# A change to a kernel

A Trainium2 kernel in raw Bass. Each change is traced through the code before it is run; then its result is given, and at the end why.

## The inputs

From the reference program:

~~~python
kernel_name = 'mk_seq_preln_d4_jaxref_r8_82fd76'
~~~

The reference program's inputs, by name, type and shape:

~~~text
L0_attn_x: float32 [2, 1024, 256]
L0_attn_Wq: float32 [256, 256]
L0_attn_bq: float32 [256]
L0_attn_Wk: float32 [256, 256]
L0_attn_bk: float32 [256]
L0_attn_Wv: float32 [256, 256]
L0_attn_bv: float32 [256]
L0_attn_Wo: float32 [256, 256]
L0_attn_bo: float32 [256]
L0_ffn_in_gamma: float32 [256]
L0_ffn_in_beta: float32 [256]
L0_ffn_agg_w: float32 [256, 256]
L0_ffn_agg_b: float32 [256]
L0_ffn_pn_gamma: float32 [256]
L0_ffn_pn_beta: float32 [256]
L0_ffn_d1_w: float32 [256, 1024]
L0_ffn_d1_b: float32 [1024]
L0_ffn_d2_w: float32 [1024, 256]
L0_ffn_d2_b: float32 [256]
L0_ffn_bc_w: float32 [256, 256]
L0_ffn_bc_b: float32 [256]
L0_ffn_gate_w: float32 [256, 256]
L0_ffn_gate_b: float32 [256]
L0_ffn_out_gamma: float32 [256]
L0_ffn_out_beta: float32 [256]
L1_attn_Wq: bfloat16 [4, 256, 256]
L1_attn_bq: bfloat16 [4, 256]
L1_attn_Wk: bfloat16 [4, 256, 256]
L1_attn_bk: bfloat16 [4, 256]
L1_attn_Wv: bfloat16 [4, 256, 256]
L1_attn_bv: bfloat16 [4, 256]
L1_attn_Wo: bfloat16 [4, 256, 256]
L1_attn_bo: bfloat16 [4, 256]
L1_ffn_w_norm: float32 [256]
L1_ffn_w_router: float32 [256, 32]
L1_ffn_w_gate: float32 [32, 256, 176]
L1_ffn_w_up: float32 [32, 256, 176]
L1_ffn_w_down: float32 [32, 176, 256]
L1_ffn_sw_gate: float32 [256, 704]
L1_ffn_sw_up: float32 [256, 704]
L1_ffn_sw_down: float32 [704, 256]
L1_ffn_w_shared_gate: float32 [256, 1]
L2_attn_ln_w: float32 [256]
L2_attn_ln_b: float32 [256]
L2_attn_in_proj_w: float32 [1288, 256]
L2_attn_dt_bias: float32 [8]
L2_attn_A_log: float32 [8]
L2_attn_Dp: float32 [8]
L2_attn_norm_w: float32 [512]
L2_attn_out_proj_w: float32 [256, 512]
L2_attn_fc1_w: float32 [1024, 256]
L2_attn_fc1_b: float32 [1024]
L2_attn_fc2_w: float32 [256, 1024]
L2_attn_fc2_b: float32 [256]
L2_ffn_gate_w: float32 [8, 256]
L2_ffn_expert_gate: float32 [8, 176, 256]
L2_ffn_expert_up: float32 [8, 176, 256]
L2_ffn_expert_down: float32 [8, 256, 176]
L2_ffn_shared_gate: float32 [352, 256]
L2_ffn_shared_up: float32 [352, 256]
L2_ffn_shared_down: float32 [256, 352]
L3_attn_w_qkvz: float32 [8192, 256]
L3_attn_w_ba: float32 [64, 256]
L3_attn_conv_w: float32 [6144, 1, 4]
L3_attn_A_log: float32 [32]
L3_attn_dt_bias: float32 [32]
L3_attn_norm_weight: float32 [64]
L3_attn_w_out: float32 [256, 2048]
L3_ffn_w_gate_up: float32 [2048, 256]
L3_ffn_w_proj: float32 [256, 1024]
~~~

## The kernel

This version passes the check below. Parts that the changes do not touch are left out, as marked.

~~~python
import numpy as np
from contextlib import ExitStack
import concourse.bass as bass
from concourse import mybir
FIRST_STAGE, LAST_STAGE = 0, 7
F32 = mybir.dt.float32
# ... lines 7 to 12 stand in the diff
P = 128
B, S, H = 2, 1024, 256
T = B * S
NT = T // P
KC = H // P
BANK = 512
class Core:
    def __init__(self, nc, es, dram):
        self.nc, self.dram = nc, dram
        sb = lambda name, shape, dt=F32: es.enter_context(nc.sbuf_tensor(name, shape, dt))
# ... lines 23 to 25 left out
        self.ident = sb("ident", [P, P])
        self.ones = sb("ones", [P, P])
        self.eps = sb("eps", [P, 4])
        self.ps = es.enter_context(nc.psum_tensor("ps", [P, 8, BANK], F32))
class Phase:
    def __init__(self, core, tag):
        self.core, self.nc, self.tag, self.es, self.sems = core, core.nc, tag, ExitStack(), []
# ... lines 33 to 41 left out
    def sb(self, name, shape, dt=F32):
        return self.es.enter_context(self.nc.sbuf_tensor(f"{self.tag}_{name}", shape, dt))
    def sem(self, name):
        self.sems.append(self.nc.alloc_semaphore(f"{self.tag}_{name}"))
        return self.sems[-1]
    def block(self):
        return self.es.enter_context(self.nc.Block())
def load_and_constants(core):
    nc = core.nc
    with Phase(core, "init") as ph:
        loaded, filled, shaped = ph.sem("loaded"), ph.sem("filled"), ph.sem("shaped")
        block = ph.block()
        @block.sync
        def _(sp):
            sp.dma_start(core.x[:], core.dram["x"]).then_inc(loaded, 16)
            sp.wait_ge(loaded, 16)
        @block.gpsimd
        def _(pool):
            pool.memset(core.ident[:], 0.0).then_inc(filled, 1)
            pool.memset(core.ones[:], 1.0)
            for i, v in enumerate((1e-5, 1e-6, float(np.finfo(np.float32).eps), 1.0)):
                pool.memset(core.eps[:, i:i + 1], v)
            pool.wait_ge(filled, 1)
            pool.affine_select(out=core.ident[:], in_=core.ident[:], compare_op=ALU.not_equal, fill=1.0,
                               base=0, pattern=[[-1, P]], channel_multiplier=1).then_inc(shaped, 1)
            pool.wait_ge(shaped, 1)
def store(core):
    nc = core.nc
    with Phase(core, "out") as ph:
        stored = ph.sem("stored")
        block = ph.block()
        @block.sync
        def _(sp):
            sp.dma_start(core.dram["out"], core.x[:]).then_inc(stored, 16)
            sp.wait_ge(stored, 16)
def layer_norm(core, tag):
    nc = core.nc
    with Phase(core, tag) as ph:
# ... lines 80 to 83 left out
        stats_ready, mv_ready, std_ready, rstd_ready = (ph.sem(n) for n in ("stats", "mv", "std", "rstd"))
        h_ready, turned, copied = ph.sem("h"), ph.sem("turned"), ph.sem("copied")
        block = ph.block()
        @block.vector
        def _(dve):
            for t in range(NT):
                dve.bn_stats(stats[:, t, :], core.x[:, t, :]).then_inc(stats_ready, 1)
            for t in range(NT):
                dve.wait_ge(stats_ready, t + 1)
                dve.bn_aggr(mv[:, t, :], stats[:, t, :]).then_inc(mv_ready, 1)
            dve.wait_ge(std_ready, 1)
            dve.reciprocal(rstd[:], std[:]).then_inc(rstd_ready, 1)
            dve.wait_ge(rstd_ready, 1)
            for t in range(NT):
                dve.tensor_scalar(core.h[:, t, :], core.x[:, t, :], mv[:, t, 0:1], rstd[:, t:t + 1],
                                  ALU.subtract, ALU.mult).then_inc(h_ready, 1)
        @block.scalar
        def _(act):
            act.wait_ge(mv_ready, NT)
            act.activation(std[:], mv[:, :, 1], ACT.Sqrt, bias=core.eps[:, 0:1]).then_inc(std_ready, 1)
            for u in range(NT // 2):
                act.wait_ge(turned, u + 1)
                act.activation(core.hT[:, :, u * 2 * P:(u + 1) * 2 * P],
                               core.ps[:, u % 4, :].rearrange("p (k n) -> p k n", k=KC), ACT.Copy).then_inc(copied, 1)
        @block.tensor
        def _(pe):
            for u in range(NT // 2):
                if u >= 4:
                    pe.wait_ge(copied, u - 3)
                pe.wait_ge(h_ready, 2 * u + 2)
                for k in range(KC):
                    for j in range(2):
                        c = k * 2 * P + j * P
                        last = pe.transpose(core.ps[:, u % 4, c:c + P], core.h[:, 2 * u + j, k * P:(k + 1) * P],
                                            core.ident[:])
                last.then_inc(turned, 1)
# ... lines 120 to 123 left out
NQ = S // P
def attention0(core):
    nc, ps, hT, dram = core.nc, core.ps, core.hT, core.dram
    with Phase(core, "a0") as ph:
# ... lines 128 to 133 left out
        identb, pickb = ph.sb("identb", [P, P], BF16), ph.sb("pickb", [P, HF0 * PA0, P], BF16)
# ... lines 135 to 139 left out
        mx = ph.sb("mx", [P, B * NQ, 2, NH0])
        mrow = ph.sb("mrow", [P, B * NQ, NH0])
        negT = ph.sb("negT", [P, T], BF16)
        prob = ph.sb("prob", [P, 3, 2, BANK])
        tail = ph.sb("tail", [P, 4, BANK])
        rot = prob
# ... lines 146 to 148 left out
        names = ("const", "const2", "wload0", "wload1", "wvload", "zero", "idb", "proj", "rotd", "qr", "kr", "qb", "kzd", "vproj", "vd", "smax", "mxd", "mrw", "negd",
                 "mturn", "negt", "sc", "pr", "pv", "ocop", "osum", "rcp", "onrm", "yout", "xadd")
        (const, const2, wload0, wload1, wvload, zeroed, idb, proj, rotd, q_ready, k_ready, qb_ready, kz_ready, vproj, v_done, smax, mx_ready, mrow_ready,
         neg_ready, mturned, neg_turned, scores, probs, pv_done, o_copied, o_sum, rcp, o_norm, y_done, x_added) = (
            ph.sem(n) for n in names)
        block = ph.block()
# ... lines 155 to 157 left out
        spans = [(f, p, b, qt, part, sg) for f in range(HF0) for p in range(PA0) for b in range(B) for qt in range(NQ)
# ... lines 159 to 163 left out
        rounds = [(w, kt) for w, (f, b, qb, p) in enumerate(windows) for kt in range(4 * qb + 4)]
        last_kt = lambda w: 4 * windows[w][2] + 3
        first_col = lambda w, kt: max(kt * P - windows[w][2] * BANK, 0)
        NW, NR = len(windows), len(rounds)
        done = [2 * n + 2 for n in range(NR)]
        end_of = {w: max(n for n, (ww, _) in enumerate(rounds) if ww == w) for w in range(NW)}
        @block.sync
        def _(sp):
            sp.dma_start(wqk[:, 0], dram["a0_wqk"][:, 0]).then_inc(wload0, 16)
            for dst, name in ((bqk, "a0_bqk"), (cos, "a0_cos"), (sin, "a0_sin"), (par, "a0_par")):
                sp.dma_start(dst[:], dram[name]).then_inc(const, 16)
            sp.dma_start(wqk[:, 1], dram["a0_wqk"][:, 1]).then_inc(wload1, 16)
            sp.dma_start(wv[:], dram["a0_wv"]).then_inc(wvload, 16)
            for dst, name in ((bv, "a0_bv"), (strip, "a0_strip"), (pick, "a0_pick"), (wo, "a0_wo")):
                sp.dma_start(dst[:], dram[name]).then_inc(const2, 16)
        @block.gpsimd
        def _(pool):
# ... lines 181 to 185 left out
            pool.tensor_copy(identb[:], core.ident[:]).then_inc(idb, 1)
            pool.wait_ge(zeroed, 5)
            pool.affine_select(out=causal[:], in_=causal[:], compare_op=ALU.is_ge, fill=-1.0e30, base=0,
                               pattern=[[-1, P]], channel_multiplier=1).then_inc(idb, 1)
            pool.affine_select(out=causalT[:], in_=causalT[:], compare_op=ALU.is_ge, fill=-1.0e30, base=0,
                               pattern=[[1, P]], channel_multiplier=-1).then_inc(idb, 1)
            for n, (f, i, c) in enumerate(pairs):
                if n == NPF:
                    pool.wait_ge(const2, 16 * 4)
                    pool.tensor_copy(pickb[:], pick[:]).then_inc(idb, 1)
# ... lines 196 to 202 left out
        def _(pe):
# ... lines 204 to 230 left out
            pe.wait_ge(idb, 3)
            pe.wait_ge(rotd, 2 * NPF)
            for n, (f, p, b, qt, part, sg) in enumerate(spans):
# ... lines 234 to 244 left out
                if is_diag:
                    for j in range(2):
                        last = pe.matmul(ps[:, 2 * (n % 3) + j, k1 - k0 - P:k1 - k0], identb[:], causal[:], start=False, stop=True)
# ... lines 248 to 256 left out
            for w in range(4):
                for j in range(4):
                    last = pe.transpose(ps[:, w, j * P:(j + 1) * P], negm[:, 4 * w + j, :], core.ident[:])
                last.then_inc(mturned, 1)
            pe.wait_ge(idb, 4)
            pe.wait_ge(v_done, NVW)
            pe.wait_ge(neg_turned, 4)
            def score(n):
                w, kt = rounds[n]
# ... lines 266 to 285 left out
            def values(n):
                w, kt = rounds[n]
# ... lines 288 to 311 left out
            for t in range(NT):
                if t >= 8:
                    pe.wait_ge(x_added, t - 7)
# ... lines 315 to 317 left out
                last.then_inc(y_done, 1)
        def copy_out(act, w, n):
# ... lines 320 to 322 left out
            act.activation(oun[:, w % 2, :], ps[:, 6 + w % 2, :], ACT.Copy).then_inc(o_copied, 1)
        @block.scalar
        def _(act):
            act.wait_ge(const, 16 * 4)
            for n, (f, i, c) in enumerate(pairs):
                tok = slice(i * BANK, (i + 1) * BANK)
                if c == 0:
                    act.wait_ge(q_ready, n // 2 + 1)
                    act.activation(qbf[:, f, tok], q[:, f, tok], ACT.Copy).then_inc(qb_ready, 1)
# ... lines 332 to 338 left out
            for w in range(4):
                act.wait_ge(mturned, w + 1)
                act.activation(negT[:, w * BANK:(w + 1) * BANK], ps[:, w, :], ACT.Copy).then_inc(neg_turned, 1)
# ... lines 342 to 354 left out
        def _(dve):
# ... lines 356 to 404 left out
            for t in range(NT):
                dve.wait_ge(y_done, t + 1)
                dve.tensor_tensor(core.x[:, t, :], ps[:, t % 8, 0:H], core.x[:, t, :], ALU.add).then_inc(x_added, 1)
# ... lines 408 to 437 left out
class Chain:
    def __init__(self, eng, sem, base=0):
        self.eng, self.sem, self.base, self.n = eng, sem, base, 0
    def link(self, ins):
        self.n += 1
        ins.then_inc(self.sem, 1)
        self.eng.wait_ge(self.sem, self.base + self.n)
# ... lines 445 to 447 left out
def thought0(core):
    nc, ps, hT, dram = core.nc, core.ps, core.hT, core.dram
    with Phase(core, "f0") as ph:
# ... lines 451 to 464 left out
        (load, g_done, gated, summed, squared, var_sum, std_ready, t_ready, lin, a_ready, gelu, dlin, rep_ready, bc_done,
         bc_ready, dve_own, pool_own, o_ready, stat, aggr, so_ready, norm, load_first, sig, biased) = (ph.sem(n) for n in (
             "load", "g_done", "gated", "summed", "squared", "var_sum", "std", "t", "lin", "a", "gelu", "dlin", "rep", "bc_done",
             "bc", "dve", "pool", "o", "stat", "aggr", "so", "norm", "load_first", "sig", "biased"))
        block = ph.block()
        HALF = NT // B
# ... lines 471 to 473 left out
        both = lambda v: v.unsqueeze(2).broadcast_to([P, v.shape[1], B])
        over = lambda v: v.unsqueeze(1).broadcast_to([P, KC, B])
        @block.sync
        def _(sp):
            for dst, name in ((cols, "f0_cols"), (agg, "f0_agg"), (gate_w, "f0_gate_w")):
                sp.dma_start(dst[:], dram[name]).then_inc(load_first, 16)
            for dst, name in ((d1, "f0_d1"), (d2, "f0_d2"), (bc, "f0_bc"), (bc_b, "f0_bc_b"), (gate_b, "f0_row_gate_b"), (out_g, "f0_row_g"), (out_b, "f0_row_b")):
                src = dram[name]
                if name.startswith("f0_row"):
                    src = src.broadcast_to([P, H])
                sp.dma_start(dst[:], src).then_inc(load, 16)
# ... lines 485 to 538 left out
        def _(act):
            def gate_copy(s, j):
                act.wait_ge(g_done, 4 * s + j + 1)
                act.activation(gate[:, bass.ds(4 * s + j, 1), :].rearrange("p o n -> p (o n)"), ps[:, j, 0:H],
                               ACT.Copy).then_inc(gated, 1)
# ... lines 544 to 554 left out
            for c in range(4):
                if c == 1:
                    act.wait_ge(bc_done, 1)
                    act.activation(bcast[:], chain.rearrange("p (b n) -> p b n", b=B), ACT.Copy).then_inc(bc_ready, 1)
# ... lines 559 to 565 left out
        def _(dve):
# ... lines 567 to 607 left out
            def moments_own(b):
                for n in range(b * HALF, (b + 1) * HALF):
                    i = n - b * HALF
                    if i < ON_POOL:
                        dve.wait_ge(o_ready, b * ON_POOL + i + 1)
# ... lines 613 to 636 left out
        def _(pool):
# ... lines 638 to 645 left out
            for b in range(B):
                for n in range(b * HALF, b * HALF + ON_POOL):
                    pool.wait_ge(sig, n // 4 + 1)
                    own.link(pool.tensor_tensor(o[:, n, :], gate[:, n, :], bcast[:, b, :], ALU.mult))
                    pool.tensor_tensor(o[:, n, :], o[:, n, :], core.h[:, n, :], ALU.add).then_inc(o_ready, 1)
# ... lines 651 to 654 left out
def layout_thought0(a):
    g = lambda n: a["L0_ffn_" + n]
    cols = np.zeros((P, 16 + MC0), np.float32)
    for i, n in enumerate(("in_gamma", "in_beta", "pn_gamma", "pn_beta", "agg_b", "d2_b")):
# ... lines 659 to 665 left out
QB = BANK // P
def attention1(core):
    nc, ps, hT, dram = core.nc, core.ps, core.hT, core.dram
    with Phase(core, "a1") as ph:
        w16, b16 = ph.sb("w16", [P, LAYERS1, 4, KC, H], BF16), ph.sb("b16", [P, LAYERS1, 4, KC], BF16)
        w, bias = ph.sb("w", [P, 4, KC, H]), ph.sb("bias", [P, 4, KC])
        wqk, wvo = ph.sb("wqk", [P, KC, H]), ph.sb("wvo", [P, KC, H + 1])
        bvo, bqk, bqbk = ph.sb("bvo", [P, 2, KC]), ph.sb("bqk", [P, KC]), ph.sb("bqbk", [P, 1])
        qT, other = ph.sb("qT", [P, KC, T]), ph.sb("other", [P, KC, T])
        v, rowc = ph.sb("v", [P, NT, H]), ph.sb("rowc", [P, NT])
        prob = ph.sb("prob", [P, 2, S])
# ... lines 677 to 685 stand in the diff
        flow = ((hT, other), (other, hT))
        QBLOCKS = [(m, tb) for tb in range(T // BANK) for m in range(KC)]
        NV = len(QBLOCKS)
        SPAN = 1.0 / 16.0
        @block.sync
        def _(sp):
            sp.dma_start(b16[:, 0:LAYERS1], dram["a1_b"]).then_inc(load0, 16)
            sp.dma_start(w16[:, 0], dram["a1_w"][:, 0]).then_inc(load0, 16)
            sp.dma_start(w16[:, 1:LAYERS1], dram["a1_w"][:, 1:]).then_inc(load, 16)
            ternary.transfers(sp)
        @block.tensor
        def _(pe):
            def prepare(l):
                pe.wait_ge(w_ready, 2 * l + 2)
                for n, (left, right, done) in enumerate(((0, 1, wqk_done), (2, 3, wvo_done))):
# ... lines 701 to 705 left out
                for n, (left, right) in enumerate(((3, 2), (1, 0), (0, 1))):
# ... lines 707 to 709 left out
                                      start=(k == 0), stop=(k == KC - 1))
                for k in range(KC):
                    last = pe.matmul(ps[:, 2, 3 * KC:3 * KC + 1], bias[:, 0, k:k + 1].broadcast_to([P, P]), bias[:, 1, k:k + 1],
                                     start=(k == 0), stop=(k == KC - 1))
# ... lines 714 to 720 stand in the diff
                    for kt in range(NQ):
                        last = pe.matmul(ps[:, 6 + m, :], v[:, b * NQ + kt, m * P:(m + 1) * P], probT[:, blk % 2, kt, :],
                                         start=(kt == 0), stop=(kt == NQ - 1))
                    last.then_inc(o_done, 1)
            def layer(l, xT):
                pe.wait_ge(wqk_ready, l + 1)
                for n, (m, tb) in enumerate(QBLOCKS):
# ... lines 728 to 733 left out
                    if m == 0 and tb == T // BANK - 1 and l > 0:
                        pe.wait_ge(o_ready, 8 * l)
# ... lines 736 to 748 left out
                for n in range(NT + 1):
                    if n < NT:
                        b = n // NQ
                        if n >= 2:
                            pe.wait_ge(p_ready, NT * l + n - 1)
                        for half in range(2):
                            for k in range(KC):
                                last = pe.matmul(ps[:, 2 * (n % 2) + half, :], qT[:, k, n * P:(n + 1) * P],
                                                 xT[:, k, b * S + half * BANK:b * S + (half + 1) * BANK],
                                                 start=(k == 0), stop=(k == KC - 1))
                        last.then_inc(s_done, 1)
                    if n > QB and n % QB == 1:
                        weighted(l, n // QB - 1)
                    if n >= 1:
                        r = n - 1
                        pe.wait_ge(pn_ready, NT * l + r + 1)
# ... lines 765 to 779 stand in the diff
            for u in range(NT // 2):
                if u >= 4:
                    pe.wait_ge(x_added, u - 3)
                for j in range(2):
                    t = 2 * u + j
                    for m in range(KC):
# ... lines 786 to 791 stand in the diff
                act.wait_ge(wqk_done, l + 1)
                act.activation(wqk[:], ps[:, 0, :].rearrange("p (m n) -> p m n", m=KC), ACT.Copy).then_inc(wqk_ready, 1)
            def output(l, s, blk):
                for m in range(KC):
# ... lines 796 to 801 stand in the diff
                    act.wait_ge(q_done, NV * l + n + 1)
                    act.activation(qT[:, m, tb * BANK:(tb + 1) * BANK], ps[:, n % 4, :], ACT.Identity,
                                   bias=bqk[:, m:m + 1]).then_inc(q_ready, 1)
                if l + 1 < LAYERS1:
                    act.activation(w[:], w16[:, l + 1], ACT.Copy).then_inc(w_ready, 1)
                    act.activation(bias[:], b16[:, l + 1], ACT.Copy).then_inc(w_ready, 1)
                for n in range(NT):
                    act.wait_ge(nb_ready, NT * l + n + 1)
                    if n >= 2:
                        act.wait_ge(turned, 2 * NT * l + 2 * n - 2)
                    act.activation(prob[:, n % 2, :], ps[:, 2 * (n % 2):2 * (n % 2) + 2, :].rearrange("p a n -> p (a n)"),
                                   ACT.Exp, bias=nbias[:, n % 2:n % 2 + 1], scale=SPAN,
# ... lines 814 to 819 stand in the diff
            act.wait_ge(load0, 32)
            act.activation(w[:], w16[:, 0], ACT.Copy).then_inc(w_ready, 1)
            act.activation(bias[:], b16[:, 0], ACT.Copy).then_inc(w_ready, 1)
            product(0)
            act.wait_ge(load, 16)
# ... lines 825 to 827 left out
        def _(dve):
# ... lines 829 to 836 left out
            def layer(l, s):
                own = Chain(dve, own_dve, LINKS * NT * l)
                dve.wait_ge(vec_ready, l + 1)
                for t in range(NT):
                    dve.wait_ge(v_done, NT * l + t + 1)
                    dve.tensor_scalar(rowc[:, t:t + 1], ps[:, 4 + t % 2, H:H + 1], bqbk[:, 0:1], None, ALU.add)
                    dve.tensor_copy(v[:, t, :], ps[:, 4 + t % 2, 0:H]).then_inc(v_ready, 1)
                def transposed(r):
                    blk, q = r // QB, r % QB
                    for half in range(2):
# ... lines 847 to 854 stand in the diff
                    dve.wait_ge(s_done, NT * l + n + 1)
                    own.link(dve.tensor_reduce(top, ps[:, 2 * (n % 2):2 * (n % 2) + 2, :].rearrange("p a n -> p (a n)"), AX.X, ALU.max))
                    own.link(dve.tensor_scalar(top, top, row, -SPAN, ALU.add, ALU.mult))
                    dve.scalar_tensor_tensor(out=neg, in0=row, scalar=SPAN, in1=top, op0=ALU.mult, op1=ALU.add).then_inc(nb_ready, 1)
                    if n >= 1:
                        transposed(n - 1)
                    dve.wait_ge(p_ready, NT * l + n + 1)
                    own.link(dve.reciprocal(rinv[:, n % 2:n % 2 + 1], rs[:, n % 2:n % 2 + 1]))
                    dve.tensor_scalar(prob[:, n % 2, :], prob[:, n % 2, :], rinv[:, n % 2:n % 2 + 1], None,
                                      ALU.mult).then_inc(pn_ready, 1)
# ... lines 865 to 873 left out
            for u in range(NT // 2):
                dve.wait_ge(y_done, u + 1)
                xs = core.x[:, 2 * u:2 * u + 2, :]
                dve.tensor_tensor(xs, ps[:, u % 4, :].rearrange("p (t n) -> p t n", t=2), xs, ALU.add).then_inc(x_added, 1)
# ... lines 878 to 902 left out
def shared_rows(pe, core, blocks, sgu, sd, hid, gu, hid_ready, down, x_added):
    ps, hT = core.ps, core.hT
    for b, tb in enumerate(blocks):
# ... lines 906 to 915 left out
        for j in range(4):
            if b >= 1 and j % 2 == 0:
                pe.wait_ge(x_added, 4 * b + j - 2)
# ... lines 919 to 930 left out
def route1(core, rows_in, wv, gidx, sgu, sd, sgate, wgu, wd):
    nc, ps, hT, dram, x1 = core.nc, core.ps, core.hT, core.dram, core.h
    with Phase(core, "r1") as ph:
        wn, wr = ph.sb("wn", [P, H]), ph.sb("wr", [P, KC, E1 + 1])
        before, base = ph.sb("before", [P, P]), ph.sb("base", [P, E1])
# ... lines 936 to 941 left out
        prob, left = ph.sb("prob", [P, NT, pad]), ph.sb("left", [P, NT, pad])
# ... lines 943 to 949 left out
        (load, zeroed, zero_put, consts, x_h, ss_ready, std_ready, x1_ready, turned, hT_ready, logit, ex_in, ex_ready,
         own_dve, mask_ready, counted, routed, scattered, gu, silu_ready, hid_ready, down, x_added, sg_ready, groups) = (
            ph.sem(n) for n in ("load", "zeroed", "zero_put", "consts", "x_h", "ss", "std", "x1", "turned", "hT", "logit", "ex_in",
                                "ex", "own_dve", "mask", "counted", "routed", "scattered", "gu", "silu", "hid", "down",
                                "x_added", "sg", "groups"))
        block = ph.block()
        NTB = T // BANK
        HALF = NT // 2
# ... lines 958 to 960 left out
        def _(sp):
            sp.dma_start(wn[:], dram["m1_wn"].broadcast_to([P, H])).then_inc(load, 16)
            for dst, name in ((wr, "m1_wr"), (sgu, "m1_sgu"), (sd, "m1_sd")):
                sp.dma_start(dst[:], dram[name]).then_inc(load, 16)
            sp.wait_ge(zeroed, 1)
            for i in range(4):
                sp.dma_start(rows_in.rearrange("(p r) n -> p (r n)", p=P)[:, i * 2048:(i + 1) * 2048],
                             zero[:]).then_inc(zero_put, 16)
            for g in range(2):
                sp.dma_start(wgu[:, g], dram["m1_wgu"][g].rearrange("p e k n -> p (e k n)")).then_inc(groups, 16)
                sp.dma_start(wd[:, g], dram["m1_wd"][g].rearrange("p e k n -> p (e k n)")).then_inc(groups, 16)
            sp.wait_ge(groups, 16 * 4)
        @block.gpsimd
        def _(pool):
            pool.memset(zero[:], 0.0).then_inc(zeroed, 1)
            pool.memset(before[:], 1.0).then_inc(consts, 1)
            pool.memset(prob[:], 2.0).then_inc(consts, 1)
# ... lines 978 to 996 left out
        def _(act):
# ... lines 998 to 1001 left out
            for u in range(NT // 2):
                act.wait_ge(turned, u + 1)
                act.activation(hT[:, :, u * 2 * P:(u + 1) * 2 * P], ps[:, u % 4, :].rearrange("p (k n) -> p k n", k=KC),
                               ACT.Copy).then_inc(hT_ready, 1)
# ... lines 1006 to 1012 left out
        def _(pe):
            for u in range(NT // 2):
# ... lines 1015 to 1017 left out
                for k in range(KC):
                    for j in range(2):
                        c = k * 2 * P + j * P
                        last = pe.transpose(ps[:, u % 4, c:c + P], x1[:, 2 * u + j, k * P:(k + 1) * P], core.ident[:])
                last.then_inc(turned, 1)
# ... lines 1023 to 1035 left out
            shared_rows(pe, core, range(NTB // 2), sgu, sd, hid, gu, hid_ready, down, x_added)
        @block.vector
        def _(dve):
            own = Chain(dve, own_dve)
# ... lines 1040 to 1059 left out
            own.link(dve.tensor_tensor(prob[:, :, 0:E1], ex[:], each(linv[:]), ALU.mult))
            for t in range(NT):
                last = dve.max(top[:, t, :], prob[:, t, 0:E1])
            own.link(last)
            own.link(dve.memset(top[:, :, TOP1:8], 2.0))
            for t in range(NT):
                last = dve.match_replace(left[:, t, :], top[:, t, :], prob[:, t, :], -1.0)
            own.link(last)
            dve.tensor_tensor(mask[:], left[:, :, 0:E1], prob[:, :, 0:E1], ALU.not_equal).then_inc(mask_ready, 1)
# ... lines 1069 to 1094 left out
            own.link(dve.tensor_tensor(val[:, 2, :, :], val[:, 2, :, :], prob[:, :, 0:E1], ALU.mult))
# ... lines 1096 to 1100 left out
            for tb in range(NTB // 2):
# ... lines 1102 to 1106 left out
                for j in range(4):
                    t = 4 * tb + j
                    dve.wait_ge(down, t // 2 + 1)
                    dve.scalar_tensor_tensor(out=core.x[:, t, :], in0=ps[:, 6 + j // 2, (j % 2) * H:(j % 2 + 1) * H],
                                             scalar=sgate[:, t:t + 1], in1=core.x[:, t, :], op0=ALU.mult,
                                             op1=ALU.add).then_inc(x_added, 1)
def expert_rows1(core, rows_in, rows_out, wgu, wd):
    nc, ps, dram = core.nc, core.ps, core.dram
    with Phase(core, "e1") as ph:
# ... lines 1116 to 1118 left out
        loaded = [ph.sem("loaded0"), ph.sem("loaded1")]
        y_free = [ph.sem("y_free0"), ph.sem("y_free1")]
        turned, xT_ready, gu, silu_ready, hid_ready, down, y_ready = (
            ph.sem(n) for n in ("turned", "xT", "gu", "silu", "hid", "down", "y"))
        block = ph.block()
# ... lines 1124 to 1127 left out
        def _(sp):
            def one(ap, g, dims):
                return ap[bass.ds(g, 1)].rearrange(f"o p {dims} -> (o p) {dims}")
            for s in range(2):
                sp.dma_start(xe[:, s], one(xin, s, "e n")).then_inc(loaded[s], 16)
            with sp.Fori(1, NG // 2) as i:
                for s in range(2):
                    g = 2 * i + s
                    sp.wait_ge(down, g - 1)
                    sp.dma_start(wgu[:, s], one(dram["m1_wgu"], g, "e k n")).then_inc(loaded[s], 16)
                    sp.dma_start(wd[:, s], one(dram["m1_wd"], g, "e k n")).then_inc(loaded[s], 16)
                    sp.dma_start(xe[:, s], one(xin, g, "e n")).then_inc(loaded[s], 16)
        @block.tensor
        def _(pe):
            with pe.Fori(0, NG // 2) as i:
                for s in range(2):
                    n = 2 * i + s
                    pe.wait_ge(loaded[s], 48 * i + 16)
                    for e in range(EG):
# ... lines 1147 to 1149 left out
                        if e % 2:
                            last.then_inc(turned, 1)
# ... lines 1152 to 1168 left out
        def _(act):
# ... lines 1170 to 1172 left out
            with act.Fori(0, NG // 2) as i:
                for s in range(2):
# ... lines 1175 to 1181 left out
                    act.activation(y[:, s].rearrange("p e n -> p (e n)"), ps[:, 6:8, :].rearrange("p a n -> p (a n)"),
                                   ACT.Copy).then_inc(y_ready, 1)
# ... lines 1184 to 1188 left out
        def _(dve):
            with dve.Fori(0, NG // 2) as i:
                for s in range(2):
                    n = 2 * i + s
                    for b in range(2):
                        dve.wait_ge(turned, 2 * n + b + 1)
                        dve.tensor_copy(xeT[:, 2 * b:2 * b + 2].rearrange("p e k n -> p (e k n)"), ps[:, b, :]).then_inc(xT_ready, 1)
                    for e in range(EG):
                        dve.wait_ge(silu_ready, EG * n + e + 1)
                        dve.tensor_tensor(hid[:, e, :, :], ps[0:FH1, 2 + e, 2 * P:4 * P].rearrange("p (q n) -> p q n", q=2),
                                          silu[:, e, :, :], ALU.mult).then_inc(hid_ready, 1)
def combine1(core, rows_out, wv, gidx, sgu, sd, sgate):
    nc, ps = core.nc, core.ps
    RING = 8
    with Phase(core, "c1") as ph:
        row = ph.sb("row", [P, RING, H])
        silu, hid = ph.sb("silu", [P, 3, BANK]), ph.sb("hid", [P, 2, SC, BANK])
        fetched = [ph.sem(f"fetched{i}") for i in range(RING)]
        added, gu, silu_ready, hid_ready, down, x_added = (ph.sem(n) for n in ("added", "gu", "silu", "hid", "down", "x_added"))
        block = ph.block()
# ... lines 1209 to 1211 left out
        def _(pool):
            for n in range(NT * TOP1):
                t, r = n // TOP1, n % TOP1
                if n >= RING:
                    pool.wait_ge(added, n - RING + 1)
                pool.indirect_dma_start(out=row[:, n % RING, :], out_offset=None, in_=rows_out,
                                        in_offset=bass.IndirectOffsetOnAxis(ap=gidx[:, r, t:t + 1], axis=0),
                                        bounds_check=E1 * CAP1 - 1, oob_is_err=False).then_inc(fetched[n % RING], 16)
        @block.tensor
        def _(pe):
            shared_rows(pe, core, blocks, sgu, sd, hid, gu, hid_ready, down, x_added)
        @block.scalar
        def _(act):
            shared_silu(act, core, silu, gu, hid_ready, silu_ready)
        @block.vector
        def _(dve):
            def add_rows(t):
                for r in range(TOP1):
# ... lines 1230 to 1233 left out
                    elif t >= NT // 2:
                        dve.wait_ge(x_added, t - NT // 2 + 1)
                    dve.scalar_tensor_tensor(out=core.x[:, t, :], in0=row[:, n % RING, :], scalar=wv[:, r, t:t + 1],
                                             in1=core.x[:, t, :], op0=ALU.mult, op1=ALU.add).then_inc(added, 1)
            for b, tb in enumerate(blocks):
# ... lines 1239 to 1244 left out
                for j in range(4):
                    t = 4 * tb + j
                    dve.wait_ge(down, 2 * b + j // 2 + 1)
                    dve.scalar_tensor_tensor(out=core.x[:, t, :], in0=ps[:, 6 + j // 2, (j % 2) * H:(j % 2 + 1) * H],
                                             scalar=sgate[:, t:t + 1], in1=core.x[:, t, :], op0=ALU.mult,
                                             op1=ALU.add).then_inc(x_added, 1)
# ... lines 1251 to 1276 left out
def affine_norm2(core):
    nc, ps, dram, h = core.nc, core.ps, core.dram, core.h
    with Phase(core, "n2") as ph:
# ... lines 1280 to 1282 left out
        load, stat, aggr, std_ready, own_dve, x_h, centred, scaled, h_ready, turned, copied = (
            ph.sem(n) for n in ("load", "stat", "aggr", "std", "own_dve", "x_h", "centred", "scaled", "h", "turned", "copied"))
        block = ph.block()
        @block.sync
        def _(sp):
            sp.dma_start(w[:], dram["s2_ln_w"].broadcast_to([P, H])).then_inc(load, 16)
            sp.dma_start(b[:], dram["s2_ln_b"].broadcast_to([P, H])).then_inc(load, 16)
        @block.gpsimd
        def _(pool):
            for t in range(NT):
                pool.tensor_tensor(core.x[:, t, :], core.x[:, t, :], h[:, t, :], ALU.add).then_inc(x_h, 1)
# ... lines 1294 to 1316 left out
        def _(act):
            act.wait_ge(aggr, NT)
            act.activation(std[:], mv[:, :, 1], ACT.Sqrt, bias=core.eps[:, 0:1]).then_inc(std_ready, 1)
            for u in range(NT // 2):
                act.wait_ge(turned, u + 1)
                act.activation(core.hT[:, :, u * 2 * P:(u + 1) * 2 * P],
                               ps[:, u % 4, :].rearrange("p (k n) -> p k n", k=KC), ACT.Copy).then_inc(copied, 1)
        @block.tensor
        def _(pe):
            for u in range(NT // 2):
                if u >= 4:
                    pe.wait_ge(copied, u - 3)
                pe.wait_ge(h_ready, 2 * u + 2)
                for k in range(KC):
                    for j in range(2):
                        c = k * 2 * P + j * P
                        last = pe.transpose(ps[:, u % 4, c:c + P], h[:, 2 * u + j, k * P:(k + 1) * P], core.ident[:])
                last.then_inc(turned, 1)
def scan2(core, y):
    nc, ps, hT, dram = core.nc, core.ps, core.hT, core.dram
    with Phase(core, "c2") as ph:
# ... lines 1338 to 1345 left out
        upto, after = ph.sb("upto", [P, P]), ph.sb("after", [P, P])
        identb, notyet = ph.sb("identb", [P, P], BF16), ph.sb("notyet", [P, 4, P], BF16)
# ... lines 1348 to 1356 left out
        (load_tok, load, const, tokp, tok_r, dt_e, dt_r, dA_r, bcp, bc_r, gp, g_r, egh_r, own_dve, zp, z_r, seg_in, segp, dec_e, cbp, m_r,
         x_r, xp_r, intra, interp, upd, inter_r, st_r, y_r, y2_r, ss_r, sd_r, nrm, turned, copied, own_pool, na_r) = (ph.sem(n) for n in (
# ... lines 1359 to 1361 left out
        block = ph.block()
# ... lines 1363 to 1366 left out
        def _(sp):
            for dst, name in ((wtok, "s2_wtok"), (dtb, "s2_dtb")):
                sp.dma_start(dst[:], dram[name]).then_inc(load_tok, 16)
            for dst, name in ((wbc, "s2_wbc"), (wz, "s2_wz")):
                sp.dma_start(dst[:], dram[name]).then_inc(load, 16)
            for dst, name, n in ((na, "s2_alog", NH2), (dp, "s2_dp", NH2), (nw, "s2_nw", DI2)):
                sp.dma_start(dst[:], dram[name].broadcast_to([P, n])).then_inc(load, 16)
        @block.gpsimd
        def _(pool):
# ... lines 1376 to 1380 left out
            pool.tensor_copy(identb[:], core.ident[:]).then_inc(const, 1)
# ... lines 1382 to 1406 left out
        def _(pe):
# ... lines 1408 to 1484 left out
            for t in range(NT):
# ... lines 1486 to 1490 left out
                last.then_inc(turned, 1)
        @block.scalar
        def _(act):
            for t in range(NT):
                act.wait_ge(tokp, t + 1)
                act.activation(tok[:, t, :], ps[:, t % 4, 0:2 * P], ACT.Copy).then_inc(tok_r, 1)
# ... lines 1497 to 1535 left out
            for t in range(NT):
                act.wait_ge(turned, t + 1)
                act.activation(y[:, t, :], ps[:, t % 4, :], ACT.Copy).then_inc(copied, 1)
# ... lines 1539 to 1606 left out
def mlp2(core, y):
    nc, ps, hT, dram = core.nc, core.ps, core.hT, core.dram
    NTB = T // BANK
    with Phase(core, "p2") as ph:
# ... lines 1611 to 1613 left out
        load_up, load, up, act_r, bias_p, out_p, x_added = (ph.sem(n) for n in ("load_up", "load", "up", "act", "bias", "out", "x"))
        block = ph.block()
        @block.sync
        def _(sp):
            for dst, name in ((f1, "s2_f1"), (b1, "s2_b1")):
                sp.dma_start(dst[:], dram[name]).then_inc(load_up, 16)
            for dst, name in ((f2, "s2_f2"), (op, "s2_op"), (b2, "s2_b2")):
                sp.dma_start(dst[:], dram[name]).then_inc(load, 16)
        @block.tensor
        def _(pe):
            pe.wait_ge(load_up, 16 * 2)
            for tb in range(NTB + 1):
# ... lines 1626 to 1637 left out
                if tb >= 1:
                    pe.wait_ge(act_r, tb * MC2)
                    for j in range(4):
                        t = 4 * (tb - 1) + j
                        if t >= 3:
                            pe.wait_ge(x_added, t - 2)
# ... lines 1644 to 1650 left out
        def _(act):
            act.wait_ge(load_up, 16 * 2)
            for n in range(NTB * MC2):
                tb, m = n // MC2, n % MC2
                act.wait_ge(up, n + 1)
                if tb >= 2:
                    act.wait_ge(out_p, 4 * (tb - 1))
                act.activation(hid[:, tb % 2, m, :], ps[:, n % 4, :], ACT.Gelu_apprx_tanh, bias=b1[:, m:m + 1]).then_inc(act_r, 1)
        @block.vector
        def _(dve):
            dve.wait_ge(bias_p, 1)
            dve.tensor_tensor(core.x[:], ps[:, 7, 0:H].unsqueeze(1).broadcast_to([P, NT, H]), core.x[:], ALU.add).then_inc(x_added, 1)
            dve.wait_ge(x_added, 1)
            for t in range(NT):
                dve.wait_ge(out_p, t + 1)
                dve.tensor_tensor(core.x[:, t, :], ps[:, 4 + t % 4, 0:H], core.x[:, t, :], ALU.add).then_inc(x_added, 1)
# ... lines 1667 to 1687 left out
def experts2(core):
    nc, ps, hT, dram = core.nc, core.ps, core.hT, core.dram
    NTB = T // BANK
    with Phase(core, "e2") as ph:
# ... lines 1692 to 1696 left out
        ex, prob, left = ph.sb("ex", [P, NT, E2]), ph.sb("prob", [P, NT, pad]), ph.sb("left", [P, NT, pad])
# ... lines 1698 to 1701 left out
        (load_r, load, const, logit, ex_in, ex_r, own_dve, w_r, turned, wT_r, gu, silu_r, wsp, hid_r, down, x_added) = (
            ph.sem(n) for n in ("load_r", "load", "const", "logit", "ex_in", "ex", "own_dve", "w", "turned", "wT", "gu", "silu", "wsp",
                                "hid", "down", "x"))
        block = ph.block()
        each = lambda v: v.unsqueeze(2).broadcast_to([P, NT, E2])
        @block.sync
        def _(sp):
            sp.dma_start(wr[:], dram["e2_wr"]).then_inc(load_r, 16)
            for dst, name in ((wgu, "e2_wgu"), (spread32, "e2_spread"), (wd, "e2_wd")):
                sp.dma_start(dst[:], dram[name]).then_inc(load, 16)
        @block.gpsimd
        def _(pool):
            pool.memset(prob[:], 2.0).then_inc(const, 1)
            pool.memset(w[:], 0.0).then_inc(const, 1)
            pool.wait_ge(const, 2)
            pool.memset(w[:, :, 0:1], 1.0).then_inc(const, 1)
            pool.wait_ge(load, 16 * 3)
            pool.tensor_copy(spread[:], spread32[:]).then_inc(const, 1)
# ... lines 1720 to 1850 left out
HALF = CH3
# ... lines 1852 to 1871 left out
    nc, ps, hT, dram = core.nc, core.ps, core.hT, core.dram
# ... lines 1873 to 1877 left out
        block = ph.block()
# ... lines 1879 to 1888 left out
        def _(sp):
            sp.dma_start(ct[:], dram["d3_const"]).then_inc(load, 16)
            sp.dma_start(wba[:], dram["d3_wba"]).then_inc(load, 16)
            sp.dma_start(dtb[:], dram["d3_dtb"]).then_inc(load, 16)
            for h in range(2):
                sp.dma_start(na[64 * h:64 * h + 64], dram["d3_alog"][h:h + 1].broadcast_to([64, PAIRS3])).then_inc(load, 16)
# ... lines 1895 to 1961 left out
def heads3(core, ct, beta, gl, eg, egr, gcs):
    nc, ps, hT, dram = core.nc, core.ps, core.hT, core.dram
    with Phase(core, "h3") as ph:
        w, wz, wo = ph.sb("w", [P, 3, KC, P]), ph.sb("wz", [P, KC, P]), ph.sb("wo", [P, H])
        cw, nw = ph.sb("cw", [P, PAIRS3, 3, TAPS3]), ph.sb("nw", [P, 1])
        identb, notyet = ph.sb("identb", [P, P], BF16), ph.sb("notyet", [P, GC3, HALF], BF16)
# ... lines 1968 to 1974 left out
        gm, dec, xT, mT, wc, u_, pT, st = (compact(n) for n in ("gm", "dec", "xT", "mT", "wc", "u", "pT", "st"))
# ... lines 1976 to 1997 left out
        block = ph.block()
# ... lines 1999 to 2009 left out
        half = lambda g: slice(BANK * g, BANK * (g + 1))
# ... lines 2011 to 2017 left out
        turned = lambda n: ps[:, n:n + 2, :].rearrange("p a (j n) -> p a j n", n=HALF)
# ... lines 2019 to 2833 left out
        self.core = core
# ... lines 2835 to 2840 left out
        core.t3_q = core.nc.dram_tensor("t3_q", [P, W3], BF16).ap()
# ... lines 2842 to 2882 left out
def turn3(core, wgu, wp, hp):
    nc, ps = core.nc, core.ps
    NG = NGU3 * H
    PIECES = 3
    with Phase(core, "q3") as ph:
        hi = ph.sb("hi", [P, W3], BF16)
        identb = ph.sb("identb", [P, P], BF16)
        loads = [ph.sem(f"load{i}") for i in range(PIECES)]
        idb, turned, copied, split = (ph.sem(n) for n in ("idb", "turned", "copied", "split"))
        block = ph.block()
# ... lines 2893 to 2895 left out
        def _(sp):
            for i, load in enumerate(loads):
                piece = slice(i * W3 // PIECES, (i + 1) * W3 // PIECES)
                sp.dma_start(hi[:, piece], core.t3_q[:, piece]).then_inc(load, 16)
        @block.gpsimd
        def _(pool):
            pool.tensor_copy(identb[:], core.ident[:]).then_inc(idb, 1)
        @block.vector
        def _(dve):
            c = Chain(dve, split)
            rest = core.h[:].rearrange("p t n -> p (t n)").rearrange("p (k t) -> p k t", k=KC)
            value = core.hT[:]
            for n in range(PARTS3):
                c.link(dve.tensor_copy(hp[:, n], value))
                if n < PARTS3 - 1:
                    c.link(dve.tensor_tensor(rest, value, hp[:, n], ALU.subtract))
                value = rest
        @block.tensor
        def _(pe):
            pe.wait_ge(idb, 1)
            NU = len(turns) // 4
            for u in range(NU):
                if u % (NU // PIECES) == 0:
                    pe.wait_ge(loads[u // (NU // PIECES)], 16)
                if u >= 4:
                    pe.wait_ge(copied, u - 3)
                for j in range(4):
                    kind, i, k = turns[4 * u + j]
                    o = i * H + k * P if kind == 0 else NG + i * HID3 + k * P
                    last = pe.transpose(psb[:, u % 4, j * P:(j + 1) * P], hi[:, o:o + P], identb[:])
                last.then_inc(turned, 1)
        @block.scalar
        def _(act):
            for u in range(len(turns) // 4):
                kind, i, k = turns[4 * u]
                act.wait_ge(turned, u + 1)
                if kind == 0:
                    act.activation(wgu[:, :, i * P:(i + 2) * P].rearrange("p k (i n) -> p i k n", i=2),
                                   psb[:, u % 4, 0:BANK].rearrange("p (i k n) -> p i k n", i=2, k=KC), ACT.Copy).then_inc(copied, 1)
                else:
                    act.activation(wp[:, k:k + 2, :].rearrange("p k n -> p (k n)"), psb[:, u % 4, 0:BANK],
                                   ACT.Copy).then_inc(copied, 1)
def mlp3(core, wgu, wp, hp):
    nc, ps = core.nc, core.ps
    NTB = T // BANK
    with Phase(core, "g3") as ph:
# ... lines 2942 to 2944 left out
        gu, silu_r, hid_r, sq_r, added, ssum, std_r, rinv_r, out_p, x_added = (
            ph.sem(n) for n in ("gu", "silu", "hid", "sq", "added", "ssum", "std", "rinv", "out", "x"))
        block = ph.block()
# ... lines 2948 to 2979 left out
        def _(pool):
            for tb in range(NTB):
                for m in range(1, MC3):
                    pool.wait_ge(sq_r, tb * MC3 + m + 1)
                    if m == 1 and tb >= 2:
                        pool.wait_ge(ssum, tb - 1)
                    if m > 1:
                        pool.wait_ge(added, tb * (MC3 - 1) + m - 1)
                    pool.tensor_tensor(total[:, tb % 2, :], total[:, tb % 2, :] if m > 1 else sq[:, tb % 2, 0, :], sq[:, tb % 2, m, :],
                                       ALU.add).then_inc(added, 1)
# ... lines 2990 to 3041 left out
        core = Core(nc, es, dram)
# ... lines 3043 to 3067 left out
~~~

## The check

Each version is built for the chip and then run in the instruction-level simulator with its race detector on. The run must end, and the outputs must be finite and agree with the reference within bounds. A version can fail by a data race, a semaphore race, a deadlock, NaN or inf, wrong values, a read of memory that it has not written, or a refusal by the build. The simulator fills memory that was never written with NaN and refuses most reads of bytes that still belong to an earlier tile.

## Change 1, to the kernel above

~~~diff
--- before.py
+++ after.py
@@ -7,6 +7,7 @@
 BF16 = mybir.dt.bfloat16
 I32 = mybir.dt.int32
 U32 = mybir.dt.uint32
+U16 = mybir.dt.uint16
 ALU = mybir.AluOpType
 ACT = mybir.ActivationFunctionType
 AX = mybir.AxisListType
@@ -677,9 +678,14 @@
         probT = ph.sb("probT", [P, 2, NQ, BANK])
         nmax, nbias, rs, rinv = (ph.sb(n, [P, 2]) for n in ("nmax", "nbias", "rs", "rinv"))
         (load0, load, w_ready, wqk_done, wqk_ready, wvo_done, wvo_ready, vec_done, vec_ready, q_done, q_ready, v_done, v_ready, s_done,
-         own_dve, nb_ready, p_ready, pn_ready, turned, pT_ready, o_done, o_ready, y_done, x_added) = (ph.sem(n) for n in (
+         own_dve, nb_ready, p_ready, pn_ready, turned, low_ready, high_ready, o_done, o_ready, y_done, x_added, idb) = (ph.sem(n) for n in (
              "load0", "load", "w", "wqk_done", "wqk", "wvo_done", "wvo", "vec_done", "vec", "q_done", "q", "v_done", "v", "s_done",
-             "own_dve", "nb", "p", "pn", "turned", "pT", "o_done", "o", "y", "x_added"))
+             "own_dve", "nb", "p", "pn", "turned", "low", "high", "o_done", "o", "y", "x_added", "idb"))
+        identb = ph.sb("identb", [P, P], BF16)
+        words = lambda ap, i: ap.bitcast(BF16)[:, i::2]
+        psw = ps[:].rearrange("p a n -> p (a n)").bitcast(BF16).rearrange("p (a w j n) -> p a w j n", a=8, w=2, n=P)
+        from_psw = ps[:].rearrange("p a n -> p (a n)").bitcast(U16).rearrange("p (a w j n) -> p a w j n", a=8, w=2, n=P)
+        probT_words = probT[:].rearrange("p b k n -> p (b k n)").bitcast(U16).rearrange("p (b k n w) -> p b k n w", b=2, k=NQ, w=2)
         ternary = Quantize3(core, ph)
         assert NQ3 == LAYERS1 and LAYERS1 % 2 == 0
         block = ph.block()
@@ -714,7 +720,8 @@
                 last.then_inc(vec_done, 1)
             def weighted(l, blk):
                 b = blk * QB // NQ
-                pe.wait_ge(pT_ready, 2 * NT * l + 2 * QB * (blk + 1))
+                pe.wait_ge(low_ready, 2 * NT * l + 2 * QB * (blk + 1))
+                pe.wait_ge(high_ready, 2 * NT * l + 2 * QB * (blk + 1))
                 for m in range(KC):
                     if blk >= 1:
                         pe.wait_ge(o_ready, 8 * l + 2 * blk + m - 1)
@@ -765,15 +772,18 @@
                         for half in range(2):
                             i = 2 * r + half
                             if r >= 1:
-                                pe.wait_ge(pT_ready, 2 * NT * l + i - 1)
+                                pe.wait_ge(low_ready, 2 * NT * l + i - 1)
+                                pe.wait_ge(high_ready, 2 * NT * l + i - 1)
                             for j in range(4):
                                 kt = 4 * half + j
-                                last = pe.transpose(ps[:, 4 + half, j * P:(j + 1) * P], prob[:, r % 2, kt * P:(kt + 1) * P], core.ident[:])
+                                for word in range(2):
+                                    last = pe.transpose(psw[:, 4 + half, word, j, :], words(prob[:, r % 2, kt * P:(kt + 1) * P], word), identb[:])
                             last.then_inc(turned, 1)
                 if l + 1 < LAYERS1:
                     prepare(l + 1)
                 weighted(l, NT // QB - 1)
             prepare(0)
+            pe.wait_ge(idb, 1)
             for l in range(LAYERS1):
                 layer(l, flow[l % 2][0])
             pe.wait_ge(o_ready, 8 * LAYERS1)
@@ -786,6 +796,9 @@
                         last = pe.transpose(ps[:, u % 4, j * H + m * P:j * H + (m + 1) * P], hT[:, m, t * P:(t + 1) * P],
                                             core.ident[:])
                 last.then_inc(y_done, 1)
+        @block.gpsimd
+        def _(pool):
+            pool.tensor_copy(identb[:], core.ident[:]).then_inc(idb, 1)
         @block.scalar
         def _(act):
             def product(l):
@@ -796,6 +809,14 @@
                     act.wait_ge(o_done, 8 * l + 2 * blk + m + 1)
                     act.activation(flow[s][1][:, m, blk * BANK:(blk + 1) * BANK], ps[:, 6 + m, :], ACT.Identity,
                                    bias=bvo[:, s, m:m + 1]).then_inc(o_ready, 1)
+            def high_words(l, r):
+                blk, qq = r // QB, r % QB
+                for half in range(2):
+                    act.wait_ge(turned, 2 * NT * l + 2 * r + half + 1)
+                    if blk >= 2:
+                        act.wait_ge(o_done, 8 * l + 2 * blk - 2)
+                    act.activation(probT_words[:, blk % 2, 4 * half:4 * half + 4, qq * P:(qq + 1) * P, 1], from_psw[:, 4 + half, 1],
+                                   ACT.Copy).then_inc(high_ready, 1)
             def layer(l, s):
                 act.wait_ge(vec_ready, l + 1)
                 for n, (m, tb) in enumerate(QBLOCKS):
@@ -814,6 +835,9 @@
                                    accum_out=rs[:, n % 2:n % 2 + 1]).then_inc(p_ready, 1)
                     if n > QB and n % QB == 1:
                         output(l, s, n // QB - 1)
+                    if n >= 1:
+                        high_words(l, n - 1)
+                high_words(l, NT - 1)
                 if l + 1 < LAYERS1:
                     product(l + 1)
                 output(l, s, NT // QB - 1)
@@ -847,8 +871,8 @@
                         dve.wait_ge(turned, 2 * NT * l + 2 * r + half + 1)
                         if blk >= 2:
                             dve.wait_ge(o_done, 8 * l + 2 * blk - 2)
-                        dve.tensor_copy(probT[:, blk % 2, 4 * half:4 * half + 4, q * P:(q + 1) * P],
-                                        ps[:, 4 + half, :].rearrange("p (k n) -> p k n", k=4)).then_inc(pT_ready, 1)
+                        dve.tensor_copy(probT_words[:, blk % 2, 4 * half:4 * half + 4, q * P:(q + 1) * P, 0],
+                                        from_psw[:, 4 + half, 0]).then_inc(low_ready, 1)
                 dve.wait_ge(v_ready, NT * l + NT)
                 for n in range(NT):
                     top, neg, row = nmax[:, n % 2:n % 2 + 1], nbias[:, n % 2:n % 2 + 1], rowc[:, n:n + 1]
~~~

### Trace

1. The diff, in order.
   - `U16` is added as a dtype name.
   - `pT_ready` becomes two semaphores, `low_ready` and `high_ready`; `idb` is new.
   - New SBUF tile `identb` [P,P] BF16 (256 bytes per partition), and the views `words`, `psw`, `from_psw` and `probT_words`.
   - `weighted` on the tensor engine waits for both new semaphores.
   - The probability transposes go from one fp32 transpose per 128 columns to two BF16 ones, into PSUM banks 4 and 5; their bank-reuse waits are doubled.
   - The tensor engine waits `idb` after `prepare(0)`; a new GpSimd block fills `identb`.
   - The scalar engine gets `high_words(l, r)`, reading banks 4 and 5 and writing `probT`, called once per row.
   - The vector engine's copy in `transposed` is cut to the low words.

2. Shapes. `ps` holds 8*512 = 4096 fp32 per partition, so 8192 two-byte elements. `(a w j n)` with a=8, w=2, n=128 gives j=4, and 8*2*4*128 = 8192. One `a` is 1024 elements, 2048 bytes, exactly one bank. Word 0 therefore takes bytes 0 to 1023 of the bank and word 1 bytes 1024 to 2047. `probT` has 2*8*512 = 8192 fp32, 16384 two-byte elements; b=2, k=8, w=2 gives n=512. Source `from_psw[:, 4 + half, 0]` is [P,4,128] and its destination [P,4,128] with step 2. The counts agree.

3. Legality of the operands. A transpose writes PSUM in its input dtype, so BF16 into BF16 is right; runs of 128 with unit step at 256-byte starts are whole aligned words, the case in which the Trainium skill's PSUM page says every element lands at its own address. `words` reads SBUF at step 2, element-aligned. Reads of PSUM as U16 are allowed on both vector and scalar engines; their output is in SBUF. A uint16 goes through fp32 exactly. GpSimd's copy touches SBUF only. `identb` is written before use: `pool.tensor_copy(...).then_inc(idb, 1)` against `pe.wait_ge(idb, 1)`, ahead of every `layer`.

4. Do low words that look like BF16 NaN spoil the values? A low half of a float can have an all-ones exponent. The move is by transpose mode with output uncast, and the readers take U16. Nothing printed turns them into arithmetic; how NaN-patterned BF16 passes through a transpose the Trainium skill does not say. This remains a smaller doubt.

5. Bank reuse by the tensor engine. For row r and half h, i = 2r + h and the wait is `i - 1` on both semaphores. At r=1, h=0 this is 1: the first copy (row 0, bank 4). At r=1, h=1 it is 2: row 0, bank 5. At r=15, h=1 it is 30: row 14, bank 5. Each engine increments once per half in order, so the thresholds name the right copies. At layer end `weighted(l, 3)` waits 32*l + 2*4*4 = 32*(l+1) on both, so the next layer's use of banks 4 and 5 follows all reads.

6. Reuse of `probT`. Row 8 is blk 2, slot 0; both copying engines wait `o_done` 8*l + 2, which is both matmul groups of blk 0. Row 12 waits 8*l + 4. The low and high writes go to alternate two-byte elements of the same range, disjoint bytes. `weighted` waits for both. This closes by element, given a detector that follows steps.

7. Can the longer scalar queue lock up? At n=1 the scalar engine finishes exp(1), then `high_words(0)` waits turned 1 and 2, which come from the tensor engine after `pn_ready` 1 on the vector queue's trip 0. At n=5 `output(0)` precedes `high_words(4)`; `o_done` needs `weighted(0)`, whose high threshold is 8, rows 0 to 3, and row 3 was copied on scalar trip 4. At n=9 `output(1)` needs 16, rows 0 to 7, copied by trip 8. After the loop `high_words(15)` comes before `product(l + 1)` and `output(l, s, 3)`; the last transposes precede `prepare(l + 1)`. No cycle appears.

8. Is `prob` still protected? Exp(n) waits turned 2n-2, which covers both halves of row n-2, now incremented after the last of eight transposes. Closed by that wait.

9. Who else touches banks 4 and 5 while a copy runs? For row r, half 0, the vector engine does `dve.wait_ge(turned, 2 * NT * l + 2 * r + half + 1)` and reads `from_psw[:, 4 + half, 0]`. The scalar engine does `act.wait_ge(turned, 2 * NT * l + 2 * r + half + 1)` and reads `from_psw[:, 4 + half, 1]`. Both are bank 4 on all 128 partitions, by step 2 the two halves of one 2 KiB bank. Is there an order between them? `low_ready` and `high_ready` are waited on by the tensor engine alone. The scalar queue has exp(n) before `high_words(n-1)`, and that waits `nb_ready`, issued before `transposed(n-1)`; nothing says the low copy has finished. The `o_done` wait is the same on both sides. So none of the printed waits orders the pair.

10. Does timing or read-only access excuse it? In mid-loop the exp may delay the scalar copy by about a microsecond, so overlap varies. After the last row there is no exp in front: r=15 lets both engines go at turned 32*l + 31, on bank 4, together. The Trainium skill's PSUM page states that a ScalarE read and a VectorE read on one bank and quadrant collide, at disjoint columns too, with wrong data. Before the change a single engine read these banks, so the exposure is new. In the printed code other banks shared by the two engines are ordered, for example exp after `nb_ready` following the vector reduce.

11. Weighing. Counts, shapes, reuse and progress hold. The unordered pair in step 9 occurs for every row of every layer and meets on the last row by construction. The remaining doubts are whether the checker counts read against read, and step 4. The forecast is a PSUM bank conflict between the scalar and vector copies of banks 4 and 5.

Verdict before the run: it fails with a data race (chance of passing: 33 in 100).

### Result

The version failed with a data race.

~~~text
PsumBankConflict: PSUM bank conflict (core 0): Activation READ(ps) and the earlier DVE READ(ps) both use PSUM bank 4, partitions 0-31, and nothing orders them: the earlier instruction is DVE instruction #613 and engine Activation is only synchronized with DVE instructions through #612.
Prior Instruction I-8909 : DVE TensorCopy wait:S[a1_turned]>=1 out=[dt.uint16@a1_probT_set:[[16384, 128], [1024, 4], [2, 128]]] in=[dt.uint16@ps_set+4096:[[8192, 128], [1, 512]]]  update:S[a1_low]++1
Current Instruction I-8209 : ACT Activation wait:S[a1_turned]>=1 out=[dt.uint16@a1_probT_set+1:[[16384, 128], [1024, 4], [2, 128]]] in=[dt.uint16@ps_set+4608:[[8192, 128], [1, 512]], 0, 1, 0] func=ActivationFunctionType.Copy  update:S[a1_high]++1
~~~

## Trying a fix

Step 9 found this fault: the DVE `update:S[a1_low]++1` copy and the Activation `update:S[a1_high]++1` copy both read bank 4 after `S[a1_turned]>=1`. Activation is synchronized only through DVE #612; it needs a wait for #613's `low_ready` increment, and likewise for every half.

~~~diff
--- before.py
+++ after.py
@@ -814,4 +814,5 @@
                 for half in range(2):
                     act.wait_ge(turned, 2 * NT * l + 2 * r + half + 1)
+                    act.wait_ge(low_ready, 2 * NT * l + 2 * r + half + 1)
                     if blk >= 2:
                         act.wait_ge(o_done, 8 * l + 2 * blk - 2)
~~~

The vector engine increments `low_ready` once per half, so the new threshold names the low copy of the same bank. The next vector read of that bank follows transposes that wait `high_ready`. The low copy of row n-1 needs nothing the scalar queue issues later, so no cycle appears in printed lines. The left-out call for row 15 and the transposing of NaN-patterned low words remain smaller risks. Chance of passing: 82 in 100.

The patched version passed the check.

The pass confirms that the wait orders each pair of reads and that no deadlock follows, left-out lines included; the patched version was not run on a chip. It cures the fault and gives up only the overlap of the two copies of one half. The forecast's "follows transposes" fails for row 15: in the printed code the next vector reads of those banks fill `rowc` and `v` in the next layer, behind `v_done`, after the waits in `weighted`.

## Why change 1 failed

The deciding rule is the bank rule, which the simulator applies and the page named in step 10 states: the ScalarE and VectorE may not be on one bank and quadrant together, two reads included. Before the change the vector queue alone copied the transposes out of banks 4 and 5, so its own order was enough. A chip would be harmed whenever the reads overlap: error 1004 and mostly wrong data.

The trace in hindsight. Step 9 decided it, and the recounts in steps 2, 5, 7 and 8 hold.

Step 10 takes for granted when the vector engine copies row 15; that call stands on left-out lines. Step 11's "meets on the last row by construction" is therefore unproven (not run). The missing order was enough at the first half of row 0.

The result settles step 11's doubt: the checker does count a read against a read. The patched version keeps the interleaved writes into `probT` and the BF16 transposes of raw words, and its values pass. Its new wait also orders the low and high writes of one half, so the pass does not test step 6's reliance on a detector that follows steps for that pair. Step 4's question about NaN patterns on a chip stays open.

To carry over. When the evacuation of a PSUM tile is split between the vector and scalar engines, work out which bank each engine's half lies in. Disjoint columns of one bank in the same 32-partition quadrant need an order between the two reads, or a bank each.
